# A change to a kernel

A Trainium2 kernel in raw Bass. Each change is traced through the code before it is run; then its result is given, and at the end why.

## The inputs

From the reference program:

~~~python
kernel_name = 'mk_gnn_preln_d2_gnn_r32_8db48f'
~~~

The reference program's inputs, by name, type and shape:

~~~text
x: float32 [625, 512]
src: int32 [10000]
dst: int32 [10000]
edge_type_3: int32 [10000]
node_type_3: int32 [625]
L0_gnn_W_rel: float32 [3, 512, 512]
L0_gnn_b_rel: float32 [3, 512]
L0_gnn_W_self: float32 [3, 512, 512]
L0_gnn_b_self: float32 [3, 512]
L1_gnn_W_qkv: float32 [1536, 512]
L1_gnn_b_qkv: float32 [1536]
L1_gnn_W_ff: float32 [512, 512]
L1_gnn_b_ff: float32 [512]
~~~

## The kernel

This version passes the check below. Parts that the changes do not touch are left out, as marked.

~~~python
from contextlib import ExitStack
import concourse.bass as bass
from concourse import mybir
F32 = mybir.dt.float32
F32R = mybir.dt.float32r
F16 = mybir.dt.float16
F8 = mybir.dt.float8e4
U32 = mybir.dt.uint32
I32 = mybir.dt.int32
ALU = mybir.AluOpType
ACT = mybir.ActivationFunctionType
AX = mybir.AxisListType
P = 128
BIG = 1.0e30
EPS = 1e-5
EXACT16 = 2048
def gnn_kernel(nc, x_d, src_d, dst_d, etype_d, ntype_d, wrel_d, brel_d, wself_d, bself_d,
               wqkv_d, bqkv_d, wff_d, bff_d, out_d):
    N, D = x_d.shape
    E = src_d.shape[0]
    R = wrel_d.shape[0]
    T = wself_d.shape[0]
    DK = 64
    H = D // DK
    KD = D // P
    NT = -(-N // P)
    NP = NT * P
    LAST = N - (NT - 1) * P
    EVEN = LAST // 16 * 16
    EL = 125
    EC = E // EL
    WIN = 32
    NW = NP // WIN
    G, F = 6, 1
    HALF = NP // 2
    SORTED = NT + T - 1
# ... lines 37 to 41 left out
    NS, NPR = 3, 6
    assert (N, D, E, R, T) == (625, 512, 10000, 3, 3) and EC * EL == E
    with ExitStack() as ctx:
# ... lines 45 to 48 left out
        xs = sb("xs", [P, NT, D], F32)
        ident = sb("ident", [P, P], F32)
# ... lines 51 to 55 left out
        ybuf = sb("ybuf", [P, 2, D], F32)
# ... lines 57 to 64 left out
        bqkv_r = sb("bqkv_r", [3 * KD, P], F32)
# ... lines 66 to 73 left out
        tile_off_i = sb("tile_off_i", [1, 8], I32)
# ... lines 75 to 81 left out
        mask_add = sb("mask_add", [P, NT, NP], F32)
        neg_max = sb("neg_max", [P, NT, H], F32)
        denom = sb("denom", [P, NT, H], F32)
        recip = sb("recip", [P, 2, H], F32)
        norm = sb("norm", [P, H], F32)
        ctx.enter_context(nc.sbuf_tensor("arena", [P, 167936 // 4], F32))
        arena0 = nc.sbuf_base - 167936
        def place(name, offset, shape, dt):
            return nc.alloc_sbuf_tensor_at(name, shape, dt, offset=arena0 + offset)
        o_y, o_w, o_r4, o_ss = 20480, 61440, 92160, 157696
# ... lines 92 to 124 left out
        bounds = place("bounds", o_r4 + 64000, [1, 3, 32], I32)
        bounds_f = place("bounds_f", o_r4 + 64384, [1, 4, 32], F32)
        tile_iota = place("tile_iota", o_r4 + 61280, [P, 8], F32)
        full = place("full", o_r4 + 61312, [P, NT], F32)
        above = place("above", o_r4 + 61344, [P, T, NT], F32)
        place_f = place("place_f", o_r4 + 61408, [P, NT, T], F32)
        place_n = place("place_n", o_r4 + 61472, [P, NT], F32)
        raw = [place("raw0", o_r4 + 49152, [P, KD, D], F32), place("raw1", o_r4 + 57344, [P, KD, D], F32)]
        raw_ff = place("raw_ff", o_y + 33280, [P, KD, D], F32)
        wqkvT = place("wqkvT", o_r4, [P, 2, KD, 3 * D], F32R)
        wffT = place("wffT", o_r4 + 49152, [P, 2, KD, D], F32R)
        h2T = place("h2T", 0, [P, 2, KD, NP], F32R)
        q_st = place("q_st", o_y, [P, H, NP], F32R)
# ... lines 138 to 151 stand in the diff
        s_fill = sem("s_fill")
        s_ident = sem("s_ident")
        s_edges = sem("s_edges")
        s_nodes = sem("s_nodes")
        s_x = sem("s_x")
        s_bias = sem("s_bias")
        s_b0 = sem("s_b0")
# ... lines 159 to 164 left out
        s_keys = sem("s_keys")
        s_prep = sem("s_prep")
# ... lines 167 to 178 left out
        s_place = sem("s_place")
        s_wself = [sem(f"s_wself{t}") for t in range(T)]
# ... lines 181 to 200 left out
        s_mask = sem("s_mask")
        s_qk = sem("s_qk")
        s_qhi = sem("s_qhi")
# ... lines 204 to 206 left out
        s_sc = sem("s_sc")
        s_smax = sem("s_smax")
        s_exp = sem("s_exp")
        s_tr = sem("s_tr")
        s_pta = sem("s_pta")
        s_ptd = sem("s_ptd")
        s_pv = sem("s_pv")
        s_norm = sem("s_norm")
        s_rb = sem("s_rb")
        s_rsb = sem("s_rsb")
        s_msg = sem("s_msg")
        s_mhi = sem("s_mhi")
        s_mlo = sem("s_mlo")
        s_ff = sem("s_ff")
        s_xb = sem("s_xb")
        s_fin = sem("s_fin")
        s_out = [sem("s_out0"), sem("s_out1")]
        schedule = [("turn", 0), ("turn", 1), ("y", 0, 0), ("win", 0), ("turn", 2), ("y", 0, 1), ("turn", 3), ("win", 1),
                    ("turn", 4), ("y", 0, 2), ("win", 2), ("y", 0, 3), ("win", 3), ("y", 0, 4)]
        for it in range(NT):
# ... lines 227 to 232 left out
        for it in range(NT):
            schedule += [("agg", 0, it), ("m", it, 0), ("m", it, 1)]
        schedule += [("agg", 1, it) for it in range(NT)]
        wt_units = [("wt", g, kt) for g in range(4) for kt in range(KD)]
        schedule += [("conv", 2), ("y", 2, 0), ("y", 2, 1)]
        for it in range(2, NT):
            schedule += [("y", 2, it)] + wt_units[2 * (it - 2):2 * (it - 1)]
        for it in range(NT):
            schedule += [("agg", 2, it), ("sum", it)]
            if it >= 2:
                schedule.append(("h2T", it - 2, 0))
            schedule.append(("ln", it))
# ... lines 245 to 252 stand in the diff
        act_units = [u for u in ring if u[0] in ("turn", "y", "sturn", "self", "wt", "h2T", "q", "k")]
        act_done = {u: n + 1 for n, u in enumerate(act_units)}
        dve_units = [u for u in ring if u[0] in ("turn", "y", "types", "m", "wt", "h2T", "v")]
        dve_done = {u: n + 1 for n, u in enumerate(dve_units)}
        m_units = [u for u in ring if u[0] == "m"]
        def m_cols(part):
            return (0, 4 * P) if part == 0 else (4 * P, P)
        TURN, PV, RB, FF, FF_STEP = 3.2, 2.8, 10.8, 2.2, 0.3
        placed = []
        for n in range(NT * H):
            placed += [(n, "score", n), (n + 0.1, "smax", n), (n + 0.7, "exp", n)]
        turn_at = [TURN + 4 * f / NT for f in range(NT * NT * H // 4)]
        for f, at in enumerate(turn_at):
# ... lines 266 to 268 left out
        for it in range(NT):
            msg_at = max(pv_at[(it + 1) * KD - 1], it * H + RB) + 0.1
            placed += [((it + 1) * H, "norm", it), (it * H + RB, "rb", it)]
            if it < NT - 1:
                placed += [(msg_at, "msg", it * KD + a) for a in range(KD)]
                placed += [(msg_at + FF + FF_STEP * kt, "ff", it * KD + kt) for kt in range(KD)]
                placed.append((msg_at + FF + FF_STEP * (KD - 1) + 0.1, "out", it))
            else:
                pair_at = [max(pv_at[it * KD + a // 2 * 2 + 1], it * H + RB) + 0.1 for a in range(KD)]
# ... lines 278 to 284 stand in the diff
        def pv_place(it, a):
            return banks[:, 4, a * P:(a + 1) * P] if it < NT - 1 else banks[:, a, 0:P]
        def split_count(n):
            return 4 * min(n, KD) + 2 * max(n - KD, 0)
        WINDOW_CHUNKS, PICK, PICKED, BOUNDS, EDGE_KEYS, MASKS, BIASES = 3, 6, 7, 10, 11, 13, 15
        BIASES_IN = 3 * 16
        FILLS = 21
        b_raw = ybuf[0:BROWS, 0, :]
        block = ctx.enter_context(nc.Block())
        @block.sync
        def _(sp):
# ... lines 296 to 300 left out
            sp.dma_start(xs[0:EVEN, NT - 1, :], x_d[(NT - 1) * P:(NT - 1) * P + EVEN, :]).then_inc(s_x, 16)
            sp.dma_start(xs[EVEN:LAST, NT - 1, :], x_d[(NT - 1) * P + EVEN:N, :]).then_inc(s_x, 16)
# ... lines 303 to 323 left out
            sp.wait_ge(s_kept, 16 * SORTED)
# ... lines 325 to 333 left out
            for it in range(NT):
                rows = P if it < NT - 1 else EVEN
                sp.wait_ge(s_fin, it + 1)
                sp.dma_start(out_d[it * P:it * P + rows, :], ybuf[0:rows, it % 2, :]).then_inc(s_out[it % 2], 16)
            it = NT - 1
            sp.dma_start(out_d[it * P + EVEN:N, :], ybuf[EVEN:LAST, it % 2, :]).then_inc(s_out[it % 2], 16)
            sp.wait_ge(s_out[0], 16 * (-(-NT // 2) + 1))
            sp.wait_ge(s_out[1], 16 * (NT // 2))
        @block.gpsimd
        def _(pool):
            nc.gpsimd.memset(ntype_i[:], 0).then_inc(s_fill, 1)
            nc.gpsimd.memset(xs[:, NT - 1, :], 0.0).then_inc(s_fill, 1)
            nc.gpsimd.memset(ident[:], 0.0).then_inc(s_fill, 1)
# ... lines 347 to 362 left out
            nc.gpsimd.tensor_copy(ident16[:], ident[:]).then_inc(s_fill, 1)
            nc.gpsimd.tensor_copy(ident_r[:], ident[:]).then_inc(s_ident, 1)
# ... lines 365 to 407 left out
            for n, u in enumerate(m_units):
                _, it, part = u
# ... lines 410 to 416 left out
            for it in range(NT):
                pool.wait_ge(s_bias, BIASES_IN)
                pool.wait_ge(s_y, it + 1)
                nc.gpsimd.tensor_tensor(xs[:, it, :], xs[:, it, :], bff_rows[:], ALU.add).then_inc(s_xb, 1)
            pool.wait_ge(s_xb, NT)
            for n, (a, hh) in enumerate(KCOPY_POOL):
                pool.wait_ge(s_qk, split_count(a + 1))
                if n:
                    pool.wait_ge(s_kcl, n)
                me, other = 64 * hh, 64 - 64 * hh
                nc.gpsimd.tensor_copy(k_lo[other:other + 64, 2 * a + hh, :],
                                      k_lo[me:me + 64, 2 * a + hh, :].bitcast(F32)).then_inc(s_kcl, 1)
            pool.wait_ge(s_kcl, len(KCOPY_POOL))
            for n in range(NT * KD):
                it, a = divmod(n, KD)
                pool.wait_ge(s_mhi, n + 1)
                nc.gpsimd.tensor_tensor(msgT[:, it % 2, 1, a], msg_f[:, a], msgT[:, it % 2, 0, a].bitcast(F32),
                                        ALU.subtract).then_inc(s_mlo, 1)
        @block.scalar
        def _(act):
# ... lines 437 to 444 left out
            for g in range(2):
                act.dma_start(b_raw[g * BG:g * BG + R, :], brel_d).then_inc(s_brow, 16)
                act.dma_start(b_raw[g * BG + R:g * BG + R + T, :], bself_d).then_inc(s_brow, 16)
            act.dma_start(bqkv_r[:], bqkv_d.rearrange("(o p) -> o p", p=P)).then_inc(s_bias, 16)
            def weights_hi(r, kt):
                act.wait_ge(s_wrel[r], 16)
                nc.scalar.activation(w_hi[r][:, kt], w_raw[r][:, kt], ACT.Copy).then_inc(s_whi, 1)
            def standard_deviation(layer, t0, t1, count):
                act.wait_ge(s_var, count)
                nc.scalar.activation(rstd[:, layer, t0:t1, 0], mv[:, layer, t0:t1, 1], ACT.Sqrt,
                                     bias=eps_c[:]).then_inc(s_std, 1)
            def store_window(w):
                act.wait_ge(s_slot, G * (w + 1))
                nc.scalar.activation(adjT[:, :, :, w * WIN:(w + 1) * WIN],
                                     banks[:, w % 2, 0:NT * R * WIN].rearrange("p (t r i) -> p t r i", t=NT, r=R),
                                     ACT.Copy).then_inc(s_adj, 1)
            def rows0(it):
                act.wait_ge(s_factor, 1 if it < 2 else 2)
                nc.scalar.activation(in0[:, it, :], xs[:, it, :], ACT.Relu, bias=shift[:, 0, it:it + 1],
                                     scale=rstd[:, 0, it, 1:2]).then_inc(s_y0, 1)
# ... lines 465 to 467 left out
            nc.scalar.activation(bhl[:], b_raw, ACT.Copy).then_inc(s_bhi, 1)
            act.wait_ge(s_x, 48)
            act.dma_start(sorted_d.rearrange("(t p) d -> p t d", p=P),
                          zero_fill[:, 0:D].unsqueeze(1).broadcast_to([P, SORTED, D])).then_inc(s_zero, 16)
# ... lines 472 to 479 left out
            def unit_part(u):
# ... lines 481 to 490 left out
                elif kind == "y":
                    _, r, it = u
# ... lines 493 to 502 left out
                elif kind == "wt":
                    _, g, kt = u
                    if u == ("wt", 0, 0):
                        act.wait_ge(s_mask, len(m_units))
                        act.wait_ge(s_conv, R)
                    to = wqkvT[:, 0, kt, g * D:(g + 1) * D] if g < 3 else wffT[:, 0, kt, :]
                    ins = nc.scalar.activation(to, bank(u), ACT.Copy)
                else:
                    _, a, half = u
                    n = a if kind == "k" else KD + a
                    if n == 0:
# ... lines 514 to 525 stand in the diff
                if u == ("y", 0, 3):
                    act.dma_start(bv_rows[:], bqkv_d[2 * D:3 * D].partition_broadcast(P)).then_inc(s_bias, 16)
                    act.dma_start(bff_rows[:], bff_d.partition_broadcast(P)).then_inc(s_bias, 16)
                if u[0] == "y" and u[1] == 0 and u[2] >= 1:
                    weights_hi(1, u[2] - 1)
                if u[0] == "m" and u[1] < KD and u[2] == 1:
                    weights_hi(2, u[1])
                if u[0] == "win":
                    store_window(u[1])
                    continue
                if u[0] == "agg":
                    _, r, it = u
                    n = r * NT + it
                    if n == 0:
                        act.wait_ge(s_whole, 1)
                        act.wait_ge(s_kept, 16 * SORTED)
# ... lines 542 to 547 left out
                if u[0] == "m":
                    cn = m_cols(u[2])[1]
                    act.wait_ge(s_mc, n_ln + 1)
                    if n_ln >= 2:
                        act.wait_ge(s_mask, n_ln - 1)
# ... lines 553 to 556 left out
                if u[0] == "ln":
# ... lines 558 to 562 left out
                    nc.scalar.activation(ybuf[:, it % 2, :], xs[:, it, :], ACT.Identity, bias=shift[:, 1, it:it + 1],
                                         scale=rstd[:, 1, it, 1:2]).then_inc(s_y, 1)
# ... lines 565 to 568 left out
                if u[0] == "k" and u[2] == 1:
                    a = u[1]
                    for hh in range(2):
                        me, other = 64 * hh, 64 - 64 * hh
                        act.wait_ge(s_qk, 4 * a + hh + 1)
                        nc.scalar.activation(k_hi[other:other + 64, 2 * a + hh, :],
                                             k_hi[me:me + 64, 2 * a + hh, :].bitcast(F32), ACT.Copy
                                             ).then_inc(s_kcp, 1)
                if u[0] == "q" and u[2] == 1:
                    a = u[1]
# ... lines 579 to 615 stand in the diff
            def chain(ins):
                links[0] += 1
                ins.then_inc(s_chain, 1)
                dve.wait_ge(s_chain, links[0])
            nc.vector.memset(b_raw, 0.0).then_inc(s_b0, 1)
            dve.wait_ge(s_dst, 16)
            nc.vector.tensor_reduce(chunk_mm[:, 0:1], edges_i[:, 1, :], AX.X, ALU.min).then_inc(s_keys, 1)
            nc.vector.tensor_reduce(chunk_mm[:, 1:2], edges_i[:, 1, :], AX.X, ALU.max).then_inc(s_keys, 1)
# ... lines 624 to 634 left out
            dve.wait_ge(s_prep, 1)
# ... lines 636 to 645 left out
            nc.vector.tensor_scalar(win_c[:, 2:3], win_c[:, 0:1], float(EC - 1), None, ALU.min
                                    ).then_inc(s_keys, 1)
            chain(nc.vector.scalar_tensor_tensor(out=edges_f[:, 1, :], in0=edges_f[:, 2, :], scalar=float(WIN),
                                                 in1=edges_f[:, 1, :], op0=ALU.mult, op1=ALU.add))
            nc.vector.scalar_tensor_tensor(out=edges_f[:, 0, :], in0=tiles_i[:, 0, :], scalar=-float(P),
                                           in1=edges_i[:, 0, :], op0=ALU.mult, op1=ALU.add).then_inc(s_keys, 1)
            nc.vector.tensor_scalar(edges_f[:, 1, :], edges_f[:, 1, :], 1.0, None, ALU.add).then_inc(s_keys, 1)
            dve.wait_ge(s_prep, 2)
            nc.vector.tensor_tensor(pick[:], pick_iota[:],
                                    banks[0:EC, 3, 64:64 + NW].unsqueeze(2).broadcast_to([EC, NW, G]),
                                    ALU.is_equal).then_inc(s_keys, 1)
            dve.wait_ge(s_prep, 3)
            nc.vector.tensor_copy(picked[0:EL], banks[0:EL, 4, 0:2 * NW * G].rearrange("p (k c) -> p k c", k=2)
                                  ).then_inc(s_keys, 1)
            def window_bounds():
                dve.wait_ge(s_prep, 4)
# ... lines 662 to 668 left out
                nc.vector.tensor_copy(bounds[:, 2, 0:NW + 1], bounds_f[:, 3, 0:NW + 1]).then_inc(s_keys, 1)
                nc.vector.tensor_copy(bounds[:, 0, 0:NW], bounds_f[:, 0, 0:NW]).then_inc(s_keys, 1)
                nc.vector.tensor_copy(bounds[:, 1, 0:NW], bounds_f[:, 2, 0:NW]).then_inc(s_keys, 1)
            def chunk_keys():
                nc.vector.tensor_copy(edge_keys[0:EL, :, 0:EC], banks[0:EL, 2, 192:192 + 2 * EC]
                                      .rearrange("p (k c) -> p k c", k=2)).then_inc(s_keys, 1)
# ... lines 675 to 677 left out
            def type_masks():
                dve.wait_ge(s_prep, 5)
# ... lines 680 to 682 left out
            def sorted_places():
                dve.wait_ge(s_prep, 6)
# ... lines 685 to 694 left out
                nc.vector.tensor_copy(place_u[:], place_n[:]).then_inc(s_place, 1)
            def tile_types():
# ... lines 697 to 701 left out
                nc.vector.tensor_scalar(tile_off_i[:], tile_off[:, 1, :], float(KD * D), None, ALU.mult
                                        ).then_inc(s_place, 1)
            def masks():
                dve.wait_ge(s_fill, FILLS)
                dve.wait_ge(s_type, 1 + T)
                for g in range(2):
                    nc.vector.tensor_copy(mask6[:, :, g * BG + R:g * BG + R + T], type_mask[:]
                                          ).then_inc(s_keys, 1)
            def biases():
                dve.wait_ge(s_prep, 7)
                nc.vector.tensor_copy(bqk[:, 0:KD], banks[:, 2, 400 + KD:400 + 2 * KD]).then_inc(s_keys, 1)
                nc.vector.tensor_scalar(bqk[:, KD:2 * KD], banks[:, 2, 400:400 + KD], -SCALE, None, ALU.mult
                                        ).then_inc(s_keys, 1)
# ... lines 715 to 735 left out
            def all_groups():
                with dve.If(widest > G):
                    dve.wait_ge(s_adj, NW)
                    for w in range(NW):
                        lo = dve.value_load(bounds[0:1, 0, w:w + 1], min_val=0, max_val=EC)
                        hi = dve.value_load(bounds[0:1, 1, w:w + 1], min_val=1, max_val=EC)
                        with dve.Fori(lo, hi, F) as c:
                            dve.wait_ge(s_taken, dve.snap(asked, min_val=1, max_val=1 << 20))
# ... lines 744 to 752 left out
                        nc.vector.tensor_tensor(
                            adjT_res[:, :, :, w * WIN:(w + 1) * WIN], counts, adjT[:, :, :, w * WIN:(w + 1) * WIN],
                            ALU.subtract, saturate=False).then_inc(s_stored, 1)
                nc.vector.engine_nop().then_inc(s_whole, 1)
            def unit_part(u):
# ... lines 758 to 775 left out
                elif kind == "y":
                    _, r, it = u
                    nc.vector.tensor_tensor(y_hl[r % 2][:, 1, it, :], b, y_hl[r % 2][:, 0, it, :].bitcast(F32),
                                            ALU.subtract).then_inc(s_ufree, 1)
# ... lines 780 to 783 left out
                elif kind == "wt":
                    _, g, kt = u
                    to = (lambda part: wqkvT[:, part, kt, g * D:(g + 1) * D]) if g < 3 else \
                         (lambda part: wffT[:, part, kt, :])
                    nc.vector.tensor_tensor(to(1), b, to(0).bitcast(F32), ALU.subtract).then_inc(s_ufree, 1)
                elif kind == "m":
                    _, it, part = u
# ... lines 791 to 795 left out
                                            ).then_inc(s_mc, 1)
                    nc.vector.tensor_scalar(mask_add[:, it, c0:c0 + cn], b[:, 0:cn], 0.0, BIG,
                                            ALU.is_equal, ALU.mult).then_inc(s_ufree, 1)
                elif kind == "v":
                    jt = u[1]
                    dve.wait_ge(s_bias, BIASES_IN)
                    if jt == 0:
# ... lines 803 to 814 stand in the diff
                    nc.vector.tensor_tensor(q_st[other:other + 64, 2 * a + hh, :], f[me:me + 64],
# ... lines 816 to 822 stand in the diff
                for hh in range(2):
                    me = 64 * hh
                    dve.wait_ge(s_qk, 4 * a + hh + 1)
                    nc.vector.tensor_tensor(k_lo[me:me + 64, 2 * a + hh, :], f[me:me + 64],
                                            k_hi[me:me + 64, 2 * a + hh, :].bitcast(F32), ALU.subtract
                                            ).then_inc(s_qk, 1)
                    if (a, hh) in KCOPY_DVE:
                        other = 64 - 64 * hh
                        dve.wait_ge(s_qk, 4 * a + hh + 3)
                        nc.vector.tensor_copy(k_lo[other:other + 64, 2 * a + hh, :],
                                              k_lo[me:me + 64, 2 * a + hh, :].bitcast(F32)).then_inc(s_kcd, 1)
            dve.wait_ge(s_keys, PICKED)
# ... lines 835 to 850 left out
            dve.wait_ge(s_std, 1)
            factors(0, 0, 2)
            chain(statistics0(3, NT))
            moments0(2, NT)
            hot_rows(0)
            dve.wait_ge(s_std, 2)
# ... lines 857 to 863 stand in the diff
                    dve.wait_ge(s_fill, FILLS)
                    sorted_places()
                    hot_rows(1)
                    hot_keys(1)
                if u[0] == "win":
                    w = u[1]
# ... lines 870 to 873 left out
                    if w == 6:
                        dve.wait_ge(s_keys, EDGE_KEYS)
                        widest = dve.value_load(bounds[0:1, 2, NW:NW + 1], min_val=1, max_val=EC)
# ... lines 877 to 885 left out
                elif u[0] == "conv":
                    r = u[1]
                    if r == 0:
                        dve.wait_ge(s_adj, NW)
# ... lines 890 to 894 left out
                elif u[0] == "sum":
# ... lines 896 to 898 left out
                    chain(nc.vector.tensor_tensor(self_sum[:, it, :], banks[:, it, :], self_sum[:, it, :],
                                                  ALU.add))
                    chain(nc.vector.scalar_tensor_tensor(out=xs[:, it, :], in0=self_sum[:, it, :], scalar=0.0,
                                                         in1=xs[:, it, :], op0=ALU.max, op1=ALU.add))
                    statistics(1, it).then_inc(s_var, 1)
                elif u[0] == "ln":
                    it = u[1]
                    dve.wait_ge(s_std, 3 + it)
# ... lines 907 to 964 stand in the diff
            PASSES = ((0, 0), (0, 1), (1, 0))
            pe.wait_ge(s_fill, 4)
            pe.wait_ge(s_keys, 2)
            for k in range(2):
                ins = mm(banks[0:NW, 2, k * EC:(k + 1) * EC], chunk_mm[:, k:k + 1].broadcast_to([EC, NW]),
                         ident[0:EC, 0:EC], start=(k == 0), stop=True, skip_group_check=True)
            ins.then_inc(s_prep, 1)
            pe.wait_ge(s_keys, WINDOW_CHUNKS)
            mm(banks[0:EC, 3, 64:64 + NW], win_c[:, 2:3].broadcast_to([NW, EC]), ident[0:NW, 0:NW], start=True,
               stop=True, skip_group_check=True).then_inc(s_prep, 1)
            pe.wait_ge(s_keys, PICK)
# ... lines 976 to 978 left out
            ins.then_inc(s_prep, 1)
# ... lines 980 to 985 left out
            ins.then_inc(s_prep, 1)
            pe.wait_ge(s_type, 1)
            pe.wait_ge(s_keys, PICKED)
            nc.tensor.transpose(banks[:, 4, 400:400 + NT], ntype_f[:], ident[0:NT, 0:NT]).then_inc(s_prep, 1)
# ... lines 990 to 992 left out
            def first_chunks(w):
                if w >= 2:
                    pe.wait_ge(s_adj, w - 1)
                for k in range(G):
                    pe.wait_ge(s_hot, w * G + k + 1)
                    mm(banks[:, w % 2, 0:KEYS], row_hot[:, w % 2, k, :], key_hot[:, w % 2, k, :],
                       start=(k == 0), stop=True, skip_group_check=True).then_inc(s_slot, 1)
            pe.wait_ge(s_type, 1 + T)
# ... lines 1001 to 1007 left out
            ins.then_inc(s_prep, 1)
            def all_chunks():
                with pe.If(widest > G):
                    pe.wait_ge(s_adj, NW)
                    for w in range(NW):
                        count = pe.value_load(bounds[0:1, 2, w:w + 1], min_val=1, max_val=EC)
                        if w >= 2:
                            pe.wait_ge(s_stored, w - 1)
                        mm(banks[:, w % 2, 500:501], ident16[:], ident16[:, 0:1], start=True, stop=True,
                           skip_group_check=True)
                        with pe.Fori(0, count, F):
                            pe.wait_ge(s_further, pe.snap(filled, min_val=1, max_val=1 << 20))
                            pe.reg_add(filled, filled, F)
                            for k in range(F):
                                mm(banks[:, w % 2, 0:KEYS], further_row[:, k, :], further_key[:, k, :],
                                   start=False, stop=True, skip_group_check=True).then_inc(s_taken, 1)
                        mm(banks[:, w % 2, 500:501], ident16[:], ident16[:, 0:1], start=False, stop=True,
                           skip_group_check=True).then_inc(s_again, 1)
# ... lines 1026 to 1032 left out
            def unit(u):
# ... lines 1034 to 1041 left out
                elif kind == "y":
                    _, r, it = u
# ... lines 1044 to 1061 left out
                elif kind == "self":
                    t = u[1]
                    pe.wait_ge(s_wself[min(t, T - 1)], 16)
# ... lines 1065 to 1074 left out
                elif kind == "types":
                    c0, cn = m_cols(u[1])
                    pe.wait_ge(s_keys, MASKS)
# ... lines 1078 to 1080 left out
                elif kind == "m":
                    _, it, part = u
                    tiles = range(4) if part == 0 else range(4, NT)
                    items = [(r, jt) for jt in tiles for r in range(R)]
                    def add(adj, pick, start, stop):
# ... lines 1086 to 1095 left out
                elif kind == "wt":
                    _, g, kt = u
# ... lines 1098 to 1101 left out
                elif kind in ("q", "k"):
                    _, a, half = u
# ... lines 1104 to 1125 left out
            def aggregate(r, it):
                if it == 0:
                    pe.wait_ge(s_conv, r + 1)
                    pe.wait_ge(s_ufree, dve_done[("y", r, NT - 1)])
                if r == 0:
                    if it == 0:
                        pe.wait_ge(s_whole, 1)
                        pe.wait_ge(s_ufree, dve_done[("types", 1)])
                    mm(banks[:, it, :], cnt6[:, it * P:(it + 1) * P], bhl[:], start=True, stop=False,
                       skip_group_check=True)
                pairs = [(jt, p) for jt in range(NT) for p in range(2)]
                def add(adj, c0, pick, stop):
                    for n, (jt, p) in enumerate(pick):
                        ins = mm(banks[:, it, :], adj[:, jt, c0:c0 + P], y_hl[r % 2][:, p, jt, :], start=False,
                                 stop=(stop and n == len(pick) - 1), skip_group_check=True)
                    return ins
                add(adj32[r], it * P, pairs[:-1], False)
                with pe.If(widest > EXACT16 // EL):
# ... lines 1144 to 1174 stand in the diff
                        pe.wait_ge(s_qk, split_count(KD + n // 2 + 1))
                        pe.wait_ge(s_qhi, 2 * (n // 2 + 1))
                    if n == 0:
                        pe.wait_ge(s_kcp, 2 * KD)
                        pe.wait_ge(s_kcl, len(KCOPY_POOL))
                        pe.wait_ge(s_kcd, len(KCOPY_DVE))
                    if n >= 2:
                        pe.wait_ge(s_smax, n - 1)
                    for half in range(2):
                        cols = slice(half * HALF, (half + 1) * HALF)
                        for p, k in enumerate((k_hi, k_lo)):
                            ins = mm(banks[:, 2 * (n % 2) + half, 0:HALF], q_st[:, h, it * P:(it + 1) * P],
                                     k[:, h, cols], start=(p == 0), stop=(p == 1))
                    ins.then_inc(s_sc, 1)
                elif kind == "turn":
                    pe.wait_ge(s_exp, (4 * n + 3) // NT + 1)
                    if n == 0:
                        pe.wait_ge(s_uhi, len(act_units))
                    if n >= 2:
                        pe.wait_ge(s_pta if n % 2 == 0 else s_ptd, n // 2)
# ... lines 1195 to 1201 stand in the diff
                    f = ((2 * n + 2) * NT - 1) // 4
                    pe.wait_ge(s_pta, (f + 2) // 2)
                    pe.wait_ge(s_ptd, (f + 1) // 2)
                    if a == 0 and it == NT - 1:
                        pe.wait_ge(s_smax, NT * H)
                    elif a == 0 and it >= 1:
                        pe.wait_ge(s_msg, KD * it)
                    for jt in range(NT):
                        for hh in range(2):
# ... lines 1211 to 1215 left out
                    ins.then_inc(s_pv, 1)
                elif kind == "rb":
                    pe.wait_ge(s_norm, n + 1)
                    if n >= 1:
                        pe.wait_ge(s_fin, n)
# ... lines 1221 to 1227 left out
                    ins.then_inc(s_rb, 1)
                elif kind == "ff":
                    it, kt = divmod(n, KD)
                    pe.wait_ge(s_mlo, n + 1)
                    if kt == 0:
                        pe.wait_ge(s_rsb, it + 1)
                    for k, (pl, pw) in enumerate(PASSES):
                        ins = mm(banks[:, 7, :], msgT[:, it % 2, pl, kt, :], wffT[:, pw, kt, :],
                                 start=(kt == 0 and k == 0), stop=(kt == KD - 1 and k == len(PASSES) - 1),
# ... lines 1237 to 1242 stand in the diff
        skip_runtime_bounds_check_because="the vector engine clamped them")
    return values
INPUTS = ["x", "src", "dst", "edge_type_3", "node_type_3", "L0_gnn_W_rel", "L0_gnn_b_rel", "L0_gnn_W_self",
          "L0_gnn_b_self", "L1_gnn_W_qkv", "L1_gnn_b_qkv", "L1_gnn_W_ff", "L1_gnn_b_ff"]
def kernel(**inputs):
    import numpy as np
    import concourse.bacc as bacc
# ... lines 1250 to 1252 left out
    for name in INPUTS:
        a = np.ascontiguousarray(inputs[name])
        arrays[f"in_{name}_dram"] = a
        args.append(nc.dram_tensor(f"in_{name}_dram", a.shape, mybir.dt.from_np(a.dtype), kind="ExternalInput").ap())
    shape = inputs["x"].shape
    args.append(nc.dram_tensor("out_0_dram", shape, F32, kind="ExternalOutput").ap())
# ... lines 1259 to 1261 left out
~~~

## The check

Each version is built for the chip and then run in the instruction-level simulator with its race detector on. The run must end, and the outputs must be finite and agree with the reference within bounds. A version can fail by a data race, a semaphore race, a deadlock, NaN or inf, wrong values, a read of memory that it has not written, or a refusal by the build. The simulator fills memory that was never written with NaN and refuses most reads of bytes that still belong to an earlier tile.

## Change 1, to the kernel above

~~~diff
--- before.py
+++ after.py
@@ -138,14 +138,14 @@
         k_hi = place("k_hi", o_y + 20480, [P, H, NP], F32R)
         k_lo = place("k_lo", o_w, [P, H, NP], F32R)
         v_sb = place("v_sb", o_w + 20480, [P, NT, D], F32)
-        qk_f = place("qk_f", o_ss, [P, 2, NP], F32)
-        s_sb = place("s_sb", o_r4, [P, NS, NP], F32)
-        p_sb = place("p_sb", o_r4 + 7680, [P, NPR, NP], F32)
+        qk_f = [place(f"qk_f{i}", o_ss + 2560 * (1 - i), [P, NP], F32) for i in range(2)]
+        s_sb = [place(f"s_sb{i}", o_ss + 2560 * (3, 2, 1)[i], [P, NP], F32) for i in range(NS)]
+        p_sb = [place(f"p_sb{i}", o_r4 + 2048 + 6144 * i, [P, NP], F32) for i in range(NPR)]
         pT = place("pT", 0, [P, NT * H, P], F32)
-        msg_f = place("msg_f", o_r4 + 23040, [P, KD, P], F32)
-        r_sb = place("r_sb", o_r4 + 25088, [P, KD, P], F32)
-        msgT = place("msgT", o_r4 + 27136, [P, 2, 2, KD, P], F32R)
-        norm_hl = place("norm_hl", o_r4 + 35328, [P, 2, H, DK], F32R)
+        msg_f = place("msg_f", o_r4, [P, KD, P], F32)
+        r_sb = place("r_sb", o_r4 + 4608, [P, KD, P], F32)
+        msgT = place("msgT", o_r4 + 35328, [P, 2, 2, KD, P], F32R)
+        norm_hl = place("norm_hl", o_r4 + 43520, [P, 2, H, DK], F32R)
         sorted_d = nc.dram_tensor("sorted_rows", [SP, D], F32, kind="Internal").ap()
         self_d = nc.dram_tensor("self_rows", [SP, D], F32, kind="Internal").ap()
         banks = ctx.enter_context(nc.psum_tensor("banks", [P, 8, 512], F32))
@@ -245,8 +245,11 @@
             schedule += wt_units[6 + 2 * it:8 + 2 * it]
         schedule += [("v", 0, 0), ("v", 1, 0), ("h2T", 3, 0), ("v", 2, 0), ("h2T", 4, 0), ("v", 3, 0), ("v", 4, 0)]
         schedule += [("k", a, half) for a in range(KD) for half in range(2)]
-        schedule += [("q", a, half) for a in range(KD) for half in range(2)]
-        ring = [u for u in schedule if u[0] not in ("win", "all", "conv", "agg", "sum", "ln")]
+        for a in range(KD):
+            schedule += [("q", a, 0), ("q", a, 1)]
+            if a in (1, 2):
+                schedule.append(("scores", a - 1))
+        ring = [u for u in schedule if u[0] not in ("win", "all", "conv", "agg", "sum", "ln", "scores")]
         number = {u: n for n, u in enumerate(ring)}
         def bank(u):
             return banks[:, 5 + number[u] % 3, :]
@@ -278,7 +281,8 @@
                 placed += [(pair_at[a], "msg", it * KD + a) for a in range(KD)]
                 placed += [(pair_at[-1] + FF_STEP * kt, "ff", it * KD + kt) for kt in range(KD)]
                 placed.append((pair_at[-1] + FF_STEP * KD, "out", it))
-        attention = [(kind, n) for _, kind, n in sorted(placed, key=lambda step: step[0])]
+        placed = sorted(placed, key=lambda step: step[0])
+        attention = [[(kind, n) for at, kind, n in placed if a <= at < b] for a, b in ((0, 2), (2, TURN), (TURN, 1e9))]
         KCOPY = [(a, hh) for a in range(KD) for hh in range(2)]
         KCOPY_DVE = [(a, 1) for a in range(KD - 2, KD)]
         KCOPY_POOL = [c for c in KCOPY if c not in KCOPY_DVE]
@@ -514,12 +518,44 @@
                         act.wait_ge(s_keys, BIASES)
                     if n >= 2:
                         act.wait_ge(s_qk, split_count(n - 1))
-                    ins = nc.scalar.activation(qk_f[:, n % 2, half * HALF:(half + 1) * HALF], bank(u)[:, 0:HALF],
+                    ins = nc.scalar.activation(qk_f[n % 2][:, half * HALF:(half + 1) * HALF], bank(u)[:, 0:HALF],
                                                ACT.Identity, bias=bqk[:, n:n + 1],
                                                scale=-SCALE if kind == "q" else 1.0)
                 ins.then_inc(s_uhi, 1)
             n_ln = 0
+            def attend(kind, n):
+                if kind == "exp":
+                    it, h = divmod(n, H)
+                    act.wait_ge(s_smax, n + 1)
+                    if n >= NPR:
+                        act.wait_ge(s_tr, -(-(n - NPR + 1) * NT // 4))
+                    nc.scalar.activation(p_sb[n % NPR][:], s_sb[n % NS][:], ACT.Exp, scale=-1.0,
+                                         bias=neg_max[:, it, h:h + 1],
+                                         accum_out=denom[:, it, h:h + 1]).then_inc(s_exp, 1)
+                elif kind == "fill" and n % 2 == 0:
+                    act.wait_ge(s_tr, n + 1)
+                    if 4 * n + 3 >= NT * H:
+                        act.wait_ge(s_pv, (4 * n + 3 - NT * H) // (2 * NT) + 1)
+                    nc.scalar.activation(pT[:, 4 * n % (NT * H):4 * n % (NT * H) + 4, :],
+                                         banks[:, 5 + n % 2, :].rearrange("p (s i) -> p s i", s=4), ACT.Copy
+                                         ).then_inc(s_pta, 1)
+                elif kind == "rb":
+                    act.wait_ge(s_rb, n + 1)
+                    if n >= 1:
+                        act.wait_ge(s_msg, KD * n)
+                    nc.scalar.activation(r_sb[:], banks[:, 7, :].rearrange("p (a i) -> p a i", a=KD), ACT.Copy
+                                         ).then_inc(s_rsb, 1)
+                elif kind == "msg":
+                    it, a = divmod(n, KD)
+                    act.wait_ge(s_msg, n + 1)
+                    if it >= 2:
+                        act.wait_ge(s_ff, it - 1)
+                    nc.scalar.activation(msgT[:, it % 2, 0, a], msg_f[:, a], ACT.Copy).then_inc(s_mhi, 1)
             for u in schedule:
+                if u[0] == "scores":
+                    for step in attention[u[1]]:
+                        attend(*step)
+                    continue
                 if u == ("y", 0, 0):
                     for it in range(2, NT):
                         rows0(it)
@@ -579,37 +615,10 @@
                     act.wait_ge(s_uhi, act_done[u])
                     for hh in range(2):
                         me = 64 * hh
-                        nc.scalar.activation(q_st[me:me + 64, 2 * a + hh, :], qk_f[me:me + 64, (KD + a) % 2, :],
+                        nc.scalar.activation(q_st[me:me + 64, 2 * a + hh, :], qk_f[(KD + a) % 2][me:me + 64, :],
                                              ACT.Copy).then_inc(s_qhi, 1)
-            for step in attention:
-                kind, n = step
-                if kind == "exp":
-                    it, h = divmod(n, H)
-                    act.wait_ge(s_smax, n + 1)
-                    if n >= NPR:
-                        act.wait_ge(s_tr, -(-(n - NPR + 1) * NT // 4))
-                    nc.scalar.activation(p_sb[:, n % NPR, :], s_sb[:, n % NS, :], ACT.Exp, scale=-1.0,
-                                         bias=neg_max[:, it, h:h + 1],
-                                         accum_out=denom[:, it, h:h + 1]).then_inc(s_exp, 1)
-                elif kind == "fill" and n % 2 == 0:
-                    act.wait_ge(s_tr, n + 1)
-                    if 4 * n + 3 >= NT * H:
-                        act.wait_ge(s_pv, (4 * n + 3 - NT * H) // (2 * NT) + 1)
-                    nc.scalar.activation(pT[:, 4 * n % (NT * H):4 * n % (NT * H) + 4, :],
-                                         banks[:, 5 + n % 2, :].rearrange("p (s i) -> p s i", s=4), ACT.Copy
-                                         ).then_inc(s_pta, 1)
-                elif kind == "rb":
-                    act.wait_ge(s_rb, n + 1)
-                    if n >= 1:
-                        act.wait_ge(s_msg, KD * n)
-                    nc.scalar.activation(r_sb[:], banks[:, 7, :].rearrange("p (a i) -> p a i", a=KD), ACT.Copy
-                                         ).then_inc(s_rsb, 1)
-                elif kind == "msg":
-                    it, a = divmod(n, KD)
-                    act.wait_ge(s_msg, n + 1)
-                    if it >= 2:
-                        act.wait_ge(s_ff, it - 1)
-                    nc.scalar.activation(msgT[:, it % 2, 0, a], msg_f[:, a], ACT.Copy).then_inc(s_mhi, 1)
+            for step in attention[2]:
+                attend(*step)
         @block.vector
         def _(dve):
             links = [0]
@@ -803,12 +812,12 @@
                         dve.wait_ge(s_res, R * NT)
                     nc.vector.tensor_tensor(v_sb[:, jt, :], b, bv_rows[:], ALU.add).then_inc(s_ufree, 1)
                 elif kind == "q":
-                    if u[2] == 1 and u[1] < KD - 1:
+                    if u[2] == 1:
                         split_q(u[1])
                 elif u[2] == 1:
                     split_k(u[1])
             def split_q(a):
-                f = qk_f[:, (KD + a) % 2, :]
+                f = qk_f[(KD + a) % 2][:, :]
                 for hh in range(2):
                     me, other = 64 * hh, 64 - 64 * hh
                     dve.wait_ge(s_qhi, 2 * a + hh + 1)
@@ -816,7 +825,7 @@
                                             q_st[me:me + 64, 2 * a + hh, :].bitcast(F32), ALU.subtract
                                             ).then_inc(s_qk, 1)
             def split_k(a):
-                f = qk_f[:, a % 2, :]
+                f = qk_f[a % 2][:, :]
                 for hh in range(2):
                     me = 64 * hh
                     nc.vector.tensor_copy(k_hi[me:me + 64, 2 * a + hh, :], f[me:me + 64]).then_inc(s_qk, 1)
@@ -857,7 +866,60 @@
             factors(0, 2, NT)
             asked = dve.alloc_register(name="asked_dve")
             dve.reg_mov(asked, F)
+            def attend(kind, n):
+                if kind == "smax":
+                    it, h = divmod(n, H)
+                    dve.wait_ge(s_sc, n + 1)
+                    dve.wait_ge(s_mask, 2 * (it + 1))
+                    if n >= NS:
+                        dve.wait_ge(s_exp, n - NS + 1)
+                    c = 2 * (n % 2)
+                    nc.vector.tensor_tensor_reduce(
+                        s_sb[n % NS][:].rearrange("p (a j) -> p a j", a=2), banks[:, c:c + 2, 0:HALF],
+                        mask_add[:, it, :].rearrange("p (a j) -> p a j", a=2), 1.0, 3.0e38, ALU.add, ALU.min,
+                        neg_max[:, it, h:h + 1]).then_inc(s_smax, 1)
+                elif kind == "fill" and n % 2 == 1:
+                    dve.wait_ge(s_tr, n + 1)
+                    if 4 * n + 3 >= NT * H:
+                        dve.wait_ge(s_pv, (4 * n + 3 - NT * H) // (2 * NT) + 1)
+                    nc.vector.tensor_copy(pT[:, 4 * n % (NT * H):4 * n % (NT * H) + 4, :],
+                                          banks[:, 5 + n % 2, :].rearrange("p (s i) -> p s i", s=4)
+                                          ).then_inc(s_ptd, 1)
+                elif kind == "norm":
+                    dve.wait_ge(s_exp, H * (n + 1))
+                    if n >= 1:
+                        dve.wait_ge(s_rb, n)
+                    chain(nc.vector.reciprocal(recip[:, n % 2, :], denom[:, n, :]))
+                    chain(nc.vector.scalar_tensor_tensor(out=norm[:], in0=neg_max[:, n, :], scalar=BIG / 2,
+                                                         in1=recip[:, n % 2, :], op0=ALU.is_lt, op1=ALU.mult))
+                    spread = norm[:].unsqueeze(2).broadcast_to([P, H, DK])
+                    chain(nc.vector.tensor_copy(norm_hl[:, 0], spread))
+                    nc.vector.tensor_tensor(norm_hl[:, 1], spread, norm_hl[:, 0].bitcast(F32),
+                                            ALU.subtract).then_inc(s_norm, 1)
+                elif kind == "msg":
+                    it, a = divmod(n, KD)
+                    if it == NT - 1:
+                        dve.wait_ge(s_pv, n + 1)
+                    elif a == 0:
+                        dve.wait_ge(s_pv, KD * (it + 1))
+                    if a == 0:
+                        dve.wait_ge(s_rsb, it + 1)
+                    if it >= 1:
+                        dve.wait_ge(s_mlo, n + 1 - KD)
+                    nc.vector.tensor_tensor(msg_f[:, a], pv_place(it, a), r_sb[:, a],
+                                            ALU.mult).then_inc(s_msg, 1)
+                elif kind == "out":
+                    dve.wait_ge(s_ff, n + 1)
+                    dve.wait_ge(s_xb, n + 1)
+                    if n >= 2:
+                        dve.wait_ge(s_out[n % 2], 16 * (n // 2))
+                    nc.vector.tensor_tensor(ybuf[:, n % 2, :], banks[:, 7, :], xs[:, n, :], ALU.add
+                                            ).then_inc(s_fin, 1)
             for u in schedule:
+                if u[0] == "scores":
+                    for step in attention[u[1]]:
+                        attend(*step)
+                    continue
                 if u == ("turn", 1):
                     hot_keys(0)
                 if u == ("y", 0, 0):
@@ -907,58 +969,8 @@
                     factors(1, it, it + 1)
                 else:
                     unit_part(u)
-            for step in attention:
-                kind, n = step
-                if kind == "smax":
-                    it, h = divmod(n, H)
-                    dve.wait_ge(s_sc, n + 1)
-                    dve.wait_ge(s_mask, 2 * (it + 1))
-                    if n >= NS:
-                        dve.wait_ge(s_exp, n - NS + 1)
-                    c = 2 * (n % 2)
-                    nc.vector.tensor_tensor_reduce(
-                        s_sb[:, n % NS, :].rearrange("p (a j) -> p a j", a=2), banks[:, c:c + 2, 0:HALF],
-                        mask_add[:, it, :].rearrange("p (a j) -> p a j", a=2), 1.0, 3.0e38, ALU.add, ALU.min,
-                        neg_max[:, it, h:h + 1]).then_inc(s_smax, 1)
-                    if n == 1:
-                        split_q(KD - 1)
-                elif kind == "fill" and n % 2 == 1:
-                    dve.wait_ge(s_tr, n + 1)
-                    if 4 * n + 3 >= NT * H:
-                        dve.wait_ge(s_pv, (4 * n + 3 - NT * H) // (2 * NT) + 1)
-                    nc.vector.tensor_copy(pT[:, 4 * n % (NT * H):4 * n % (NT * H) + 4, :],
-                                          banks[:, 5 + n % 2, :].rearrange("p (s i) -> p s i", s=4)
-                                          ).then_inc(s_ptd, 1)
-                elif kind == "norm":
-                    dve.wait_ge(s_exp, H * (n + 1))
-                    if n >= 1:
-                        dve.wait_ge(s_rb, n)
-                    chain(nc.vector.reciprocal(recip[:, n % 2, :], denom[:, n, :]))
-                    chain(nc.vector.scalar_tensor_tensor(out=norm[:], in0=neg_max[:, n, :], scalar=BIG / 2,
-                                                         in1=recip[:, n % 2, :], op0=ALU.is_lt, op1=ALU.mult))
-                    spread = norm[:].unsqueeze(2).broadcast_to([P, H, DK])
-                    chain(nc.vector.tensor_copy(norm_hl[:, 0], spread))
-                    nc.vector.tensor_tensor(norm_hl[:, 1], spread, norm_hl[:, 0].bitcast(F32),
-                                            ALU.subtract).then_inc(s_norm, 1)
-                elif kind == "msg":
-                    it, a = divmod(n, KD)
-                    if it == NT - 1:
-                        dve.wait_ge(s_pv, n + 1)
-                    elif a == 0:
-                        dve.wait_ge(s_pv, KD * (it + 1))
-                    if a == 0:
-                        dve.wait_ge(s_rsb, it + 1)
-                    if it >= 1:
-                        dve.wait_ge(s_mlo, n + 1 - KD)
-                    nc.vector.tensor_tensor(msg_f[:, a], pv_place(it, a), r_sb[:, a],
-                                            ALU.mult).then_inc(s_msg, 1)
-                elif kind == "out":
-                    dve.wait_ge(s_ff, n + 1)
-                    dve.wait_ge(s_xb, n + 1)
-                    if n >= 2:
-                        dve.wait_ge(s_out[n % 2], 16 * (n // 2))
-                    nc.vector.tensor_tensor(ybuf[:, n % 2, :], banks[:, 7, :], xs[:, n, :], ALU.add
-                                            ).then_inc(s_fin, 1)
+            for step in attention[2]:
+                attend(*step)
         @block.tensor
         def _(pe):
             mm = nc.tensor.matmul
@@ -1144,31 +1156,7 @@
                     pe.wait_ge(s_res, r * NT + it + 1)
                     add(res32, 0, pairs, False)
                 add(adj32[r], it * P, pairs[-1:], r == R - 1).then_inc(s_agg, 1)
-            for u in schedule:
-                if u[0] in ("conv", "sum", "ln"):
-                    continue
-                if u[0] == "win":
-                    w = u[1]
-                    first_chunks(w)
-                    if w == 6:
-                        pe.wait_ge(s_bias, BIASES_IN)
-                        nc.tensor.transpose(banks[:, 2, 400:400 + 3 * KD], bqkv_r[:], ident[0:3 * KD, 0:3 * KD]
-                                            ).then_inc(s_prep, 1)
-                    if w == 9:
-                        pe.wait_ge(s_keys, EDGE_KEYS)
-                        pe.wait_ge(s_place, 2)
-                        widest = pe.value_load(bounds[0:1, 2, NW:NW + 1], min_val=1, max_val=EC)
-                        _, offsets = nc.values_load_multi_w_load_instructions(
-                            tile_off_i[0:1, 0:SORTED], engines=(pe.engine,), min_val=0, max_val=(T - 1) * KD * D,
-                            skip_runtime_bounds_check_because="the vector engine worked them out")
-                elif u[0] == "all":
-                    all_chunks()
-                elif u[0] == "agg":
-                    aggregate(u[1], u[2])
-                else:
-                    unit(u)
-            for step in attention:
-                kind, n = step
+            def attend(kind, n):
                 if kind == "score":
                     it, h = divmod(n, H)
                     if n < H and n % 2 == 0:
@@ -1195,7 +1183,7 @@
                     for i in range(4):
                         h, jt = divmod(4 * n + i, NT)
                         ins = nc.tensor.transpose(banks[:, 5 + n % 2, i * P:(i + 1) * P],
-                                                  p_sb[:, h % NPR, jt * P:(jt + 1) * P], ident[:])
+                                                  p_sb[h % NPR][:, jt * P:(jt + 1) * P], ident[:])
                     ins.then_inc(s_tr, 1)
                 elif kind == "pv":
                     it, a = divmod(n, KD)
@@ -1237,6 +1225,35 @@
                                  skip_group_check=True)
                     if kt == KD - 1:
                         ins.then_inc(s_ff, 1)
+            for u in schedule:
+                if u[0] == "scores":
+                    for step in attention[u[1]]:
+                        attend(*step)
+                    continue
+                if u[0] in ("conv", "sum", "ln"):
+                    continue
+                if u[0] == "win":
+                    w = u[1]
+                    first_chunks(w)
+                    if w == 6:
+                        pe.wait_ge(s_bias, BIASES_IN)
+                        nc.tensor.transpose(banks[:, 2, 400:400 + 3 * KD], bqkv_r[:], ident[0:3 * KD, 0:3 * KD]
+                                            ).then_inc(s_prep, 1)
+                    if w == 9:
+                        pe.wait_ge(s_keys, EDGE_KEYS)
+                        pe.wait_ge(s_place, 2)
+                        widest = pe.value_load(bounds[0:1, 2, NW:NW + 1], min_val=1, max_val=EC)
+                        _, offsets = nc.values_load_multi_w_load_instructions(
+                            tile_off_i[0:1, 0:SORTED], engines=(pe.engine,), min_val=0, max_val=(T - 1) * KD * D,
+                            skip_runtime_bounds_check_because="the vector engine worked them out")
+                elif u[0] == "all":
+                    all_chunks()
+                elif u[0] == "agg":
+                    aggregate(u[1], u[2])
+                else:
+                    unit(u)
+            for step in attention[2]:
+                attend(*step)
 def load_bounds(eng, nc, bounds, row, nw, last):
     _, values = nc.values_load_multi_w_load_instructions(
         bounds[0:1, row, 0:nw], engines=(eng.engine,), min_val=0, max_val=last,
~~~

### Trace

1. The hunks in order.
   - Placements: `qk_f` becomes two tensors at `o_ss+2560` and `o_ss`. `s_sb` moves to `o_ss+7680/5120/2560`. `p_sb` moves to `o_r4+2048+6144*i`. `msg_f`, `r_sb`, `msgT` and `norm_hl` get new offsets.
   - Schedule: `("scores", 0)` follows q(1,1) and `("scores", 1)` follows q(2,1). `ring` excludes them.
   - `attention` is cut at 2 and at `TURN` = 3.2.
   - ACT: the attention body becomes `attend`, called mid-schedule; `qk_f` indexing changes.
   - DVE: `split_q(3)` returns to its unit and leaves `smax` 1; the body becomes `attend`.
   - PE: `attend` now stands before the schedule loop; the transpose reads `p_sb[h % NPR]`.

2. Segments. Positions below 2 are score/smax/exp of n=0 and n=1 (0, 0.1, 0.7, 1, 1.1, 1.7). Between 2 and 3.2 lie score 2, smax 2, exp 2 (2.7), score 3 and smax 3 (3.1). exp 3 (3.7) and turn 0 (3.2) fall in the third segment. The lines that place fills and pvs are left out, but a fill waits on `s_tr`, which only a turn raises. `placed` is sorted once, so every engine sees one common order.

3. Does any loop over `schedule` meet `"scores"` unprepared? The three printed ones (ACT, DVE, PE) test it first and `continue`. Gpsimd walks `m_units`. `number`, `act_done` and `dve_done` come from `ring`, whose members and order are unchanged, so bank numbers and counts stay.

4. The o_ss slots of 2560 bytes: slot 0 is `qk_f[1]`; slot 1 is both `qk_f[0]` and `s_sb[2]`; slot 2 is `s_sb[1]`; slot 3 is `s_sb[0]`. The end is 157696+10240 = 167936, exactly the arena. Is `qk_f[0]` still live when smax 2 writes `s_sb[2]`? `qk_f[0]` last holds q of a=2, since (4+2)%2 = 0. On DVE, q(2,1) runs `split_q(2)` before scores 1. It waits `s_qhi` at 5 and then 6, so both ACT copies out of `qk_f[0]` have finished; the copies themselves waited `act_done`, covering ACT's fills. The remaining reads are DVE's own subtracts, earlier on the same engine; the Trainium skill calls the VectorE queue strict FIFO, and the later op streams its writes behind those reads. q of a=3 writes `qk_f[1]`, slot 0, which no `s_sb` uses. No later fill touches slot 1.

5. Do smax 0 and 1 hit a live buffer while q runs? They write slots 3 and 2, which hold no `qk_f`. smax 3 reuses slot 3 after `s_exp` 1. Some earlier name may have occupied o_ss+5120 onward; those placement lines are left out. A `[P, NT, D]` `self_sum` would be exactly 10240 bytes, and its printed use ends in the chained DVE "sum" steps, before any smax.

6. `p_sb` against weights that q still needs. `wqkvT` is `[2, 4, 1536]` fp32: 24576 bytes per part, 6144 per kt, 2048 per g. `p_sb[i]` covers 2048 to 4608 inside chunk i: all of g=1 and 512 bytes of g=2. Which g is q? `bqk[:, 0:KD]`, used with n=a for k, comes from columns 400+KD on; the q half comes from 400; `bv_rows` comes from `bqkv_d[2*D:3*D]`. The biases therefore run q, k, v, and g=0 is taken as q (the weight selection in the matmul is left out). Bytes 0 to 2048 of each chunk survive. Are k and v finished when exp 0 writes? exp 0 waits `s_smax` 1, smax 0 waits `s_sc` 1, and score 0 stands behind every k and v matmul on PE; the skill's TensorE page says matmuls start and complete in program order. The g=1 and g=2 data are dead by then.

7. The other residents. `p_sb[0]` ends at 4608, where `r_sb` starts; `r_sb` ends at 6656, before `p_sb[1]` at 8192. `msg_f` fills 0 to 2048, before `p_sb[0]`. `p_sb[5]` ends at 32768+2560 = 35328, where `msgT` starts; its 8192 bytes end at 43520, where `norm_hl` starts; that ends at 47616, below `wffT` at 49152. `msg_f` and `r_sb` cover q weights: `r_sb` waits `s_rb`, `msg_f` waits `s_rsb`, both behind PE work after all q matmuls. `norm_hl` waits `s_exp` 8, hence score 7, again after q. `msgT` follows `s_msg`.

8. `pT` at 0 covers `h2T`, which q still reads. Fills wait `s_tr`, and turn 0 stands behind q(3,1) on PE and waits `s_uhi` at `len(act_units)`. Closed.

9. Deadlock, by hand.
   - Score 0 waits `s_qk` split_count(5) = 18 and `s_qhi` 2. k gives 16 and `split_q(0)` gives 2, both before scores 0 on DVE. ACT raises `s_qhi` to 4 through q(1,1) before exp 0. The k copies (`s_kcp` 8, `s_kcl` 6, `s_kcd` 2) depend on the k splits and on no score step.
   - ACT's q(2) waits `s_qk` 18; q(3), n=7, waits split_count(6) = 20, which is `split_q(1)`, already issued on DVE before scores 0.
   - Score 2 waits 20 and `s_smax` 1; score 3 waits `s_smax` 2. DVE's smax 2 sits after `split_q(2)`, whose `s_qhi` 6 ACT raises before exp 2. exp 2 waits smax 2 and nothing waits back.
   - PE's q(3,1) may wait for ACT to free a ring bank; ACT gets there after exp 1, which needs score 1, earlier on PE.
   - Last: score 6 waits 24, met by `split_q(3)`, which now runs before the third segment, and `s_qhi` 8, met by ACT's copies in q(3,1). No cycle appears.

10. PSUM: scores 0 to 3 use banks 0 to 3, the q units use 5 to 7. The earlier aggregates in banks 0 to 3 were read by DVE "sum"; score 0 waits for `s_qk` 18, raised later on DVE. Turns take banks 5 and 6 only after every `s_uhi`. No shared bank is open at once.

11. Semaphore races: the `s_qk` increments all come from DVE in rising order, and moving `split_q(3)` back to its unit keeps 23 and 24 last. `s_exp`, `s_smax` and `s_sc` each keep one incrementing engine.

12. Operands: the new `[P, NP]` tensors are used with matching shapes, partition starts 0 and 64 as before, and engines unchanged. The names `attend` uses (`chain`, `mm`, `PASSES`) are bound before its first call.

13. The riskiest new access is smax 2 writing `s_sb[2]` over `qk_f[0]`; `dve.wait_ge(s_qhi, 2 * a + hh + 1)` in `split_q(2)` and DVE order close it. Next is `p_sb` over dead k weights, closed through `s_smax` and `s_sc`. What remains open rests on left-out lines only: the q weight columns and the old occupants of o_ss. A pass is expected.

Verdict before the run: it passes the check (chance of passing: 85 in 100).

### Result

The version failed with a data race.

~~~text
RaceCondition: Single-core race (core 0)
WRITE(s_sb2_109) without proper synchronization with prior op READ(qk_f0_105) which is DVE instruction #330, but this WRITE is only synchronized with DVE instructions through #329.
Prior Instruction I-2532 : DVE TensorTensor wait:S[s_qhi]>=5 out=[dt.float32r@q_st_101_set+330240:[[5120, 64], [1, 640]]] in=[dt.float32@qk_f0_105_set:[[640, 64], [1, 640]], dt.float32@q_st_101_set+2560:[[5120, 64], [1, 640]]] op=AluOpType.subtract  update:S[s_qk]++1
Current Instruction I-2537 : DVE TENSOR_TENSOR_REDUCE_ADD_MIN wait:S[s_mask]>=2 out=[dt.float32@s_sb2_109_set:[[640, 128], [1, 640]], dt.float32@neg_max_set+2:[[40, 128], [1, 1]]] in=[dt.float32@banks_set:[[4096, 128], [512, 2], [1, 320]], dt.float32@mask_add_set:[[3200, 128], [1, 640]], 300000000000000000000000000000000000000, 1] isa_opcode=174 verify=True op_name=TENSOR_TENSOR_REDUCE_ADD_MIN rd1_en=True subdim=0 shape=CustomDveShape.TTSS imm2=0.0 row=2 perf_max=0 stateful=False 
  Fil
~~~

## Trying a fix

The message names two DVE instructions. Prior op #330, I-2532, waits `s_qhi` >= 5: `split_q(2)` with hh=0, reading `qk_f[0]`. Current I-2537 is smax 2, writing `s_sb[2]`; both tensors lie at `o_ss + 2560`. DVE is synchronized only through #329. The message is cut at "Fil". Between them, hh=1 waits `s_qhi` 6, an ACT count; smax 2 waits `s_sc` 3 and `s_mask` 2. Score 2 waits only `s_qk` 20, so none proves `split_q(2)` complete; issue order is no completion wait. The new `s_sb` placement and `("scores", 1)` directly after q(2,1) set it off. A repair can make smax 2 wait for both subtracts: 16 + 6 = 22 on `s_qk`. Waiting there keeps the overlap and early scores. Smax 0 and 1 avoid `qk_f`; smax 3 follows smax 2.

~~~diff
--- before.py
+++ after.py
@@ -874,4 +874,6 @@
                     if n >= NS:
                         dve.wait_ge(s_exp, n - NS + 1)
+                    if n == NS - 1:
+                        dve.wait_ge(s_qk, split_count(KD + 3))
                     c = 2 * (n % 2)
                     nc.vector.tensor_tensor_reduce(
~~~

`split_count(7)` is 22, and DVE has issued exactly those increments before smax 2, so the wait closes the reads for hh=0 and hh=1 without a cycle. Counts 23 and 24 come from `split_q(3)`, ordered after the wait. ACT's reads are covered by `s_qhi` 6. No storage or new semaphore is needed. The remaining risk is a later fault that the stop at smax 2 hid, in the moved `p_sb`, `msgT` or `norm_hl`; their printed waits appear sufficient. Chance of passing: 88 in 100.

The patched version passed the check.

The run confirms that waiting for `s_qk` 22 closes the reported order, with no deadlock and no further fault in the check; the patched version was not run on a chip. The patch cures the reported fault and keeps the whole change. The cause's "Score 2 waits only `s_qk` 20" is too narrow: score 2 also waits for `s_qhi` 4 and `s_smax` 1, which reach neither subtract.

## Why change 1 failed

The rule, which the message applies to this VectorE pair, is that an earlier read on the same engine needs a wait or an explicit drain that covers its completion before the overwrite. Score 4 is the first to demand 22 on `s_qk`, too late for smax 2. Before the change `qk_f` and `s_sb` lay in separate places, so these lines needed no such order.

Whether a chip is harmed is not settled. The VectorE page of the Trainium skill measures a stale same-engine read-after-write; the pair here is a write after a read. The hh=1 subtract stands between the reported pair, but it too reads `qk_f[0]`, on partitions 64 to 127, with no op between it and smax 2. By that page's model of held instructions smax 2 would start only after both had finished, since `mask_add` starts in another quadrant than the hh=1 subtract's first input (not run).

The trace in hindsight. Step 4 went wrong, and step 13 rested on it. It found the right pair, then closed it with "the later op streams its writes behind those reads". Strict FIFO on VectorE was taken as completion; the VectorE page says its DRAIN is no fence for data visibility.

Step 13's `dve.wait_ge(s_qhi, 2 * a + hh + 1)` shows that the scalar copies out of `qk_f[0]` ended, and says nothing of the vector reads that come after that wait.

The printed code showed the gap. Step 9 had already computed that score 2 waits for 20 on `s_qk`, short of the counts that `split_q(2)` raises, so `s_sc` could not carry the order. The kernel also waits on its own engine's counts elsewhere, as in `chain` and in `dve.wait_ge(s_qk, 4 * a + hh + 3)`; the patched version does the same before smax 2.

To carry over. When a change overlays two buffers that one engine reads and then overwrites, find a semaphore wait that reaches the completion of the last read; for VectorE, queue order alone does not satisfy this race detector.
